# A change to a kernel

A Trainium2 kernel in raw Bass. Each change is traced through the code before it is run; then its result is given, and at the end why.

## The inputs

From the reference program:

~~~python
kernel_name = 'mk_decoder_postln_d1_seqx_r8_ba56e5'
~~~

The reference program's inputs, by name, type and shape:

~~~text
x: float32 [16, 128, 128]
ctx_1024: float32 [16, 128, 128]
L0_attn_W_in: float32 [512, 128]
L0_attn_b_in: float32 [512]
L0_attn_conv_w: float32 [256, 1, 3]
L0_attn_conv_b: float32 [256]
L0_attn_W_x: float32 [96, 256]
L0_attn_W_dt: float32 [256, 64]
L0_attn_b_dt: float32 [256]
L0_attn_A_log: float32 [256, 16]
L0_attn_W_out: float32 [128, 256]
L0_attn_b_out: float32 [128]
L0_xattn_Wq: float32 [128, 128]
L0_xattn_Wk: float32 [128, 128]
L0_xattn_Wv: float32 [128, 128]
L0_xattn_Wo: float32 [128, 128]
L0_ffn_w1: float32 [128, 512]
L0_ffn_b1: float32 [512]
L0_ffn_w2: float32 [512, 128]
L0_ffn_b2: float32 [128]
~~~

## The kernel

This version passes the check below. Parts that the changes do not touch are left out, as marked.

~~~python
from contextlib import ExitStack
import concourse.bass as bass
from concourse import mybir
ALU = mybir.AluOpType
ACT = mybir.ActivationFunctionType
AX = mybir.AxisListType
F32 = mybir.dt.float32
BF16 = mybir.dt.bfloat16
PER_PAIR = {
    "xT_loaded": 16, "xtok_loaded": 16, "ctxT_loaded": 16, "out_stored": 16,
    "xc_psum": 1, "xc_sb": 2, "conv_a": 2, "conv_b": 2, "conv_done": 2, "u_ready": 1,
    "res_psum": 1, "res_biased": 1, "gate_ready": 1,
    "xp_psum": 1, "dlt_sb": 1, "bc_sb": 1, "z_psum": 1, "z_used": 4, "e_ready": 1, "w_ready": 1,
    "lnw_ready": 1, "corr_ready": 1, "log1p_ready": 1, "delta_part": 1, "delta_ready": 1, "du_ready": 1,
    "duT_psum": 1, "duT_sb": 1,
    "decay_ready": 32, "diag_ready": 8, "dbu_psum": 16, "state_ready": 16, "stateT_psum": 16, "y_acc": 32,
    "y_summed": 1, "y_gated": 1, "yT_psum": 1, "yT_sb": 1, "xbias_ready": 1, "proj_psum": 1,
    "sum1_ready": 1, "stats1": 2, "carried1": 1, "moments1": 2, "lnvar1": 1, "rguess1": 1, "newton1": 2, "rstd1": 1, "x1_ready": 2,
    "x1T_psum": 1, "x1T_sb": 1, "kv_psum": 1, "kT_sb": 1, "v_sb": 1, "q_psum": 1, "q_sb": 1,
    "kbd_ready": 8, "scores_psum": 8, "max_ready": 8, "nmax_ready": 8, "prob_ready": 32,
    "probT_psum": 8, "probT_sb": 8, "pv_psum": 8, "rsum_ready": 1, "ctx_ready": 1,
    "ctxv_psum": 1, "ctxv_sb": 1, "oproj_psum": 1,
# ... lines 23 to 28 left out
def decoder_kernel(nc, x, xT, ctxT, WinT, bin_conv, bin_gate, conv_w, conv_b, WxT, WdtT, b_dt, A_log, WoutT,
                   b_out, WqT, WkT, WvT, WoT, w1, b1, w2, b2, ident_in, mask_in, headmask_in, out):
    NB, L, D = x.shape
    P = 128
    NBLK = 2
    DI = NBLK * P
    NST = A_log.shape[2]
    RANK = WdtT.shape[0]
    CHUNK = 32
    PB = 2
    T = PB * L
    NP = NB // PB
    NG = NST // 4
    UNITS = NG * PB
    H, HD = 16, 8
    HG = H // 4
    NF = w1.shape[1] // P
    SCALE = float(HD) ** -0.5
    EPS = 1e-5
    FIX = 256.0
    RND = 1.5 * 2.0 ** 23
    KNOT = 64.0
    RND_KNOT = RND * KNOT
    assert L == P and D == P and DI == 256 and NP % 2 == 0
    with ExitStack() as ctx:
        def sb(name, shape, dt=F32):
            return ctx.enter_context(nc.sbuf_tensor(name, shape, dt))
        def bank(name):
            return ctx.enter_context(nc.psum_tensor(name, [P, 512], F32))
        S = {n: ctx.enter_context(nc.semaphore(n)) for n in PER_PAIR}
        weights_loaded = ctx.enter_context(nc.semaphore("weights_loaded"))
        consts_ready = ctx.enter_context(nc.semaphore("consts_ready"))
        zeros_ready = ctx.enter_context(nc.semaphore("zeros_ready"))
        aexp_ready = ctx.enter_context(nc.semaphore("aexp_ready"))
        def due(name, i, count):
            return i * PER_PAIR[name] + count
        def known(i):
            return isinstance(i, int)
# ... lines 67 to 77 left out
        Wout_sb = sb("Wout_sb", [P, NBLK, D])
        bout_sb = sb("bout_sb", [P, D])
        Wq_sb = sb("Wq_sb", [P, D])
        Wk_sb = sb("Wk_sb", [P, D])
        Wv_sb = sb("Wv_sb", [P, D])
        Wo_sb = sb("Wo_sb", [P, D])
# ... lines 84 to 89 left out
        ident = sb("ident", [P, P])
# ... lines 91 to 101 left out
        xbias = sb("xbias", [P, PB, D])
        ctxT_sb = sb("ctxT_sb", [P, T])
# ... lines 104 to 109 left out
        gate = [sb(f"gate{k}", [P, PB, DI]) for k in range(2)]
        dlt_sb = sb("dlt_sb", [RANK, T])
        bc = [sb(f"bc{k}", [P, PB, 2 * NST]) for k in range(2)]
# ... lines 113 to 119 left out
        delta = [sb(f"delta{k}", [P, NBLK, T]) for k in range(2)]
        du = sb("du", [P, NBLK, T])
        duT = [sb(f"duT{k}", [P, PB, DI]) for k in range(2)]
        decay = sb("decay", [P, NBLK, NG, PB, 4, L])
        diag = [sb(f"diag{k}", [P, 4, L]) for k in range(2)]
# ... lines 125 to 128 left out
        yT_sb = sb("yT_sb", [P, NBLK, T])
        sum1, sum2, sum3 = (sb(f"sum{k}", [P, PB, D]) for k in (1, 2, 3))
        x1, x2, x3 = (sb(f"x{k}", [P, PB, D]) for k in (1, 2, 3))
# ... lines 132 to 136 left out
        rstd = {k: sb(f"rstd_{k}", [P, PB]) for k in (1, 2, 3)}
        x1T_sb = sb("x1T_sb", [P, T])
        kT_sb = sb("kT_sb", [P, T])
        q_sb = sb("q_sb", [P, T])
        kbd = sb("kbd", [P, PB, H, L])
        vaug = sb("vaug", [P, PB, H, HD + 1])
        smax = sb("smax", [P, 8, 4])
        nmax = sb("nmax", [P, 8, 4])
        prob = [sb(f"prob{k}", [P, 4, L]) for k in range(2)]
        probT = [sb(f"probT{k}", [P, 4, L]) for k in range(2)]
        rsum = sb("rsum", [P, PB, H])
        ctxv = sb("ctxv", [P, PB, H, HD])
        ctxvT = sb("ctxvT", [P, T])
        x2T_sb = sb("x2T_sb", [P, T])
# ... lines 151 to 157 left out
        hq = sb("hq", [P, NF, T])
        fo = sb("fo", [P, PB, D])
        fr = sb("fr", [P, PB, D])
        DB = bank("DB")
        HT = [bank("HT0"), bank("HT1")]
        PM = bank("PM")
        SC = [bank("SC0"), bank("SC1")]
        PT = bank("PT")
        PO = bank("PO")
        loads = [
            (Win_sb[:], WinT), (bconv_in[:], bin_conv), (bgate_in[:], bin_gate.partition_broadcast(P)),
            (cw_sb[:], conv_w), (cb_sb[:], conv_b), (Wx_sb[:], WxT), (Wdt_sb[:], WdtT), (bdt_sb[:], b_dt),
# ... lines 170 to 174 left out
        ALL_WEIGHTS = 16 * len(loads)
        CONSTS = 5
        ZEROS = 7
        x_pairs = x.rearrange("(g b) t c -> g t b c", b=PB)
        out_pairs = out.rearrange("(g b) t c -> g t b c", b=PB)
        SLOTS = 3 * UNITS
        ATT = [37 + j + j // 3 for j in range(8)]
        def plan(*steps):
            slots = {}
            for place, name, arg in steps:
                slots.setdefault(place % SLOTS, []).append((place // SLOTS, name, arg))
            return slots
        def run(eng, steps, unit, do):
            def turn(i, par):
                for n in range(UNITS):
                    for part in range(3):
                        if not known(i) or 0 <= i < NP:
                            unit(i, par, n, part)
                        for lag, name, arg in steps.get(3 * n + part, []):
                            if not known(i) or 0 <= i - lag < NP:
                                do(name, arg, i - lag, (par + lag) % 2)
            for i in (-1, 0, 1, 2):
                turn(i, i % 2)
            with eng.Fori(0, (NP - 4) // 2) as g:
                turn(2 * g + 3, 1)
                turn(2 * g + 4, 0)
            for i in (NP - 1, NP, NP + 1):
                turn(i, i % 2)
        block = ctx.enter_context(nc.Block())
        @block.sync
        def _(sp):
            def load_xT(i):
                if not known(i) or i > 0:
                    sp.wait_ge(S["res_psum"], due("res_psum", i - 1, 1))
                sp.dma_start(xT_sb[:].rearrange("p (g t) -> p g t", g=1),
                             xT[:, bass.ds(i, 1), :]).then_inc(S["xT_loaded"], 16)
            def load_xtok(i):
                if not known(i) or i > 0:
                    sp.wait_ge(S["xbias_ready"], due("xbias_ready", i - 1, 1))
                sp.dma_start(xtok[:].rearrange("p (g b) c -> p g b c", g=1),
                             x_pairs[bass.ds(i, 1)].rearrange("g t b c -> t g b c")).then_inc(S["xtok_loaded"], 16)
            def load_ctxT(i):
                if not known(i) or i > 0:
                    sp.wait_ge(S["kv_psum"], due("kv_psum", i - 1, 1))
                sp.dma_start(ctxT_sb[:].rearrange("p (g t) -> p g t", g=1),
                             ctxT[:, bass.ds(i, 1), :]).then_inc(S["ctxT_loaded"], 16)
            def store(i):
                sp.wait_ge(S["x3_ready"], due("x3_ready", i, 2))
                sp.dma_start(out_pairs[bass.ds(i, 1)].rearrange("g t b c -> t g b c"),
                             x3[:].rearrange("p (g b) c -> p g b c", g=1)).then_inc(S["out_stored"], 16)
            def turn(i):
                if not known(i) or i + 2 < NP:
                    load_xT(i + 2)
                if not known(i) or 0 < i < NP:
                    load_xtok(i)
                    load_ctxT(i)
                if not known(i) or i >= 2:
                    store(i - 2)
            load_xT(0)
            for dst, src in loads:
                sp.dma_start(dst, src).then_inc(weights_loaded, 16)
            load_xtok(0)
            load_ctxT(0)
            for i in (-1, 0, 1, 2):
                turn(i)
            with sp.Fori(3, NP - 2) as i:
                turn(i)
            for i in range(NP - 2, NP + 2):
                turn(i)
            sp.wait_ge(S["out_stored"], 16 * NP)
        @block.tensor
        def _(pe):
# ... lines 247 to 249 left out
            def input_terms(i, par, n, db):
                pe.wait_ge(S["duT_sb"], due("duT_sb", i, 1))
                pe.wait_ge(S["diag_ready"], due("diag_ready", i, n + 1))
                if n > 0 or db > 0:
                    pe.wait_ge(S["state_ready"], due("state_ready", i, 2 * n + db))
                elif not known(i) or i > 0:
                    pe.wait_ge(S["state_ready"], due("state_ready", i - 1, 16))
                mm(DB[:], duT[par][:, n % PB, db * P:(db + 1) * P], diag[n % 2][:].rearrange("p a t -> p (a t)"),
                   start=True, stop=True).then_inc(S["dbu_psum"], 1)
            def transpose_states(i, n):
                pe.wait_ge(S["state_ready"], due("state_ready", i, 2 * n + 2))
                for k in range(2):
                    if n > 0:
                        pe.wait_ge(S["y_acc"], due("y_acc", i, 4 * (n - 1) + 2 * k + 2))
                    elif not known(i) or i > 0:
                        pe.wait_ge(S["y_acc"], due("y_acc", i - 1, 28 + 2 * k + 2))
                    for m in range(2):
                        for db in range(NBLK):
                            last = pe.transpose(HT[k][:, (2 * m + db) * P:(2 * m + db + 1) * P],
                                                state[n % 2][:, db, 2 * k + m, :], ident[:])
                    last.then_inc(S["stateT_psum"], 1)
            def unit(i, par, n, part):
                if part == 0:
                    input_terms(i, par, n, 1)
                elif part == 1 and n + 1 < UNITS:
                    input_terms(i, par, n + 1, 0)
                elif part == 2:
                    transpose_states(i, n)
            def do(step, arg, i, par):
                if step == "terms":
                    input_terms(i, par, 0, 0)
                if step == "xc":
                    pe.wait_ge(S["xT_loaded"], due("xT_loaded", i, 16))
                    if not known(i) or i >= 4:
                        pe.wait_ge(S["ffn_biased"], due("ffn_biased", i - 4, 1))
                    elif i >= 1:
                        pe.wait_ge(S["duT_sb"], due("duT_sb", i - 1, 1))
# ... lines 287 to 290 left out
                if step == "res":
                    pe.wait_ge(S["xc_sb"], due("xc_sb", i, 2))
                    for b in range(PB):
                        last = mm(PM[:, b * DI:(b + 1) * DI], xT_sb[:, b * L:(b + 1) * L], Win_sb[:, DI:2 * DI],
                                  start=True, stop=True)
                    last.then_inc(S["res_psum"], 1)
                if step == "xp":
                    pe.wait_ge(S["u_ready"], due("u_ready", i, 1))
                    pe.wait_ge(S["res_biased"], due("res_biased", i, 1))
                    for db in range(NBLK):
                        mm(PM[0:RANK, 0:T], Wx_sb[:, db, 0:RANK], u_sb[:, db, :], start=(db == 0), stop=(db == 1))
                    for b in range(PB):
# ... lines 303 to 312 left out
                    last.then_inc(S["z_psum"], 1)
                if step == "duT":
                    pe.wait_ge(S["du_ready"], due("du_ready", i, 1))
                    pe.wait_ge(S["z_used"], due("z_used", i, 4))
                    for b in range(PB):
                        for db in range(NBLK):
                            last = pe.transpose(PM[:, (2 * b + db) * P:(2 * b + db + 1) * P],
                                                du[:, db, b * L:(b + 1) * L], ident[:])
                    last.then_inc(S["duT_psum"], 1)
                if step == "yT":
                    pe.wait_ge(S["y_gated"], due("y_gated", i, 1))
                    if not known(i) or i > 0:
                        pe.wait_ge(S["probT_sb"], due("probT_sb", i - 1, 8))
                    for db in range(NBLK):
                        for b in range(PB):
                            last = pe.transpose(PT[:, (2 * db + b) * P:(2 * db + b + 1) * P],
                                                yg[:, b, db * P:(db + 1) * P], ident[:])
                    last.then_inc(S["yT_psum"], 1)
                if step == "proj":
                    pe.wait_ge(S["yT_sb"], due("yT_sb", i, 1))
                    for b in range(PB):
                        for db in range(NBLK):
                            last = mm(PT[:, b * D:(b + 1) * D], yT_sb[:, db, b * L:(b + 1) * L], Wout_sb[:, db, :],
                                      start=(db == 0), stop=(db == 1))
                    last.then_inc(S["proj_psum"], 1)
                if step == "kv":
                    pe.wait_ge(S["ctxT_loaded"], due("ctxT_loaded", i, 16))
                    pe.wait_ge(S["sum1_ready"], due("sum1_ready", i, 1))
                    mm(PT[:, 0:T], Wk_sb[:], ctxT_sb[:], start=True, stop=True)
                    for b in range(PB):
                        last = mm(PT[:, T + b * D:T + (b + 1) * D], ctxT_sb[:, b * L:(b + 1) * L], Wv_sb[:],
                                  start=True, stop=True)
                    last.then_inc(S["kv_psum"], 1)
                if step == "x1T":
                    pe.wait_ge(S["x1_ready"], due("x1_ready", i, 2))
                    pe.wait_ge(S["kT_sb"], due("kT_sb", i, 1))
                    pe.wait_ge(S["v_sb"], due("v_sb", i, 1))
                    for b in range(PB):
                        last = pe.transpose(PT[:, b * L:(b + 1) * L], x1[:, b, :], ident[:])
                    last.then_inc(S["x1T_psum"], 1)
                if step == "q":
                    pe.wait_ge(S["x1T_sb"], due("x1T_sb", i, 1))
                    mm(PT[:, 0:T], Wq_sb[:], x1T_sb[:], start=True, stop=True).then_inc(S["q_psum"], 1)
                if step == "scores":
                    j, (b, hg) = arg, divmod(arg, HG)
                    pe.wait_ge(S["q_sb"], due("q_sb", i, 1))
                    pe.wait_ge(S["kbd_ready"], due("kbd_ready", i, j + 1))
                    if j >= 2:
                        pe.wait_ge(S["prob_ready"], due("prob_ready", i, 4 * (j - 1)))
                    elif not known(i) or i > 0:
                        pe.wait_ge(S["h_scaled"], due("h_scaled", i - 1, 2 * j + 2))
                    mm(SC[j % 2][:], q_sb[:, b * L:(b + 1) * L],
# ... lines 365 to 368 left out
                if step == "probT":
                    j = arg
                    pe.wait_ge(S["prob_ready"], due("prob_ready", i, 4 * j + 4))
                    if j > 0:
                        pe.wait_ge(S["probT_sb"], due("probT_sb", i, j))
                    for h in range(4):
                        last = pe.transpose(PT[:, h * L:(h + 1) * L], prob[j % 2][:, h, :], ident[:])
                    last.then_inc(S["probT_psum"], 1)
                if step == "pv":
                    j, (b, hg) = arg, divmod(arg, HG)
                    pe.wait_ge(S["probT_sb"], due("probT_sb", i, j + 1))
                    if j == 0 and (not known(i) or i > 0):
                        pe.wait_ge(S["x2T_sb"], due("x2T_sb", i - 1, 1))
                    for h in range(4):
                        c = (b * H + 4 * hg + h) * (HD + 1)
                        last = mm(PO[:, c:c + HD + 1], probT[j % 2][:, h, :], vaug[:, b, 4 * hg + h, :],
                                  start=True, stop=True)
                    last.then_inc(S["pv_psum"], 1)
                if step == "ctxvT":
                    pe.wait_ge(S["ctx_ready"], due("ctx_ready", i, 1))
                    for b in range(PB):
                        last = pe.transpose(PO[:, b * L:(b + 1) * L], ctxv[:, b].rearrange("p h e -> p (h e)"), ident[:])
                    last.then_inc(S["ctxv_psum"], 1)
                if step == "oproj":
                    pe.wait_ge(S["ctxv_sb"], due("ctxv_sb", i, 1))
                    for b in range(PB):
                        last = mm(PO[:, b * D:(b + 1) * D], ctxvT[:, b * L:(b + 1) * L], Wo_sb[:], start=True, stop=True)
                    last.then_inc(S["oproj_psum"], 1)
                if step == "x2T":
                    pe.wait_ge(S["x2_ready"], due("x2_ready", i, 2))
                    for b in range(PB):
                        last = pe.transpose(PO[:, b * L:(b + 1) * L], x2[:, b, :], ident[:])
                    last.then_inc(S["x2T_psum"], 1)
                if step == "hidden":
                    k = arg
                    pe.wait_ge(S["x2T_sb"], due("x2T_sb", i, 1))
                    pe.wait_ge(S["prob_ready"], due("prob_ready", i, 28 + 4 * k))
                    for m in range(2):
                        f = 2 * k + m
                        last = mm(SC[k][:, m * T:(m + 1) * T], w1_sb[:, f * P:(f + 1) * P], x2T_sb[:],
                                  start=True, stop=True)
                    last.then_inc(S["h_psum"], 1)
                if step == "down":
                    b = arg
                    pe.wait_ge(S["hq_ready"], due("hq_ready", i, 1))
                    if not known(i) or i + 3 < NP:
                        pe.wait_ge(S["duT_sb"], due("duT_sb", i + 3, 1))
                    else:
                        pe.wait_ge(S["ffn_biased"], due("ffn_biased", i - 1, 1))
                    for f in range(NF):
                        last = mm(PM[:, b * D:(b + 1) * D], hq[:, f, b * L:(b + 1) * L], w2_sb[:, f, :],
                                  start=(f == 0), stop=(f == NF - 1))
                    last.then_inc(S["ffn_psum"], 1)
            run(pe, plan(
                (-24, "xc", 0), (-22, "res", 0), (-18, "xp", 0), (-16, "z", 0), (-8, "duT", 0), (-2, "terms", 0),
                (27, "yT", 0), (29, "proj", 0), (31, "kv", 0), (33, "x1T", 0), (35, "q", 0),
                *[(ATT[j], "scores", j) for j in range(8)],
                *[(ATT[j] + 2, "probT", j) for j in range(8)],
                *[(ATT[j] + 3, "pv", j) for j in range(8)],
                (51, "ctxvT", 0), (53, "oproj", 0), (57, "x2T", 0), (59, "hidden", 0), (60, "hidden", 1),
                (66, "down", 0), (67, "down", 1)), unit, do)
        @block.scalar
        def _(act):
            fn = act.activation
            EXP_LN = "natural_log_exp_and_others"
# ... lines 434 to 438 left out
            def rstd_guess(k, i):
                act.wait_ge(S[f"moments{k}"], due(f"moments{k}", i, 2))
                fn(lnvar[k][:], moments[k][:, :, 1], ACT.Ln, bias=eps_b[:, 0:1]).then_inc(S[f"lnvar{k}"], 1)
                act.wait_ge(S[f"lnvar{k}"], due(f"lnvar{k}", i, 1))
                fn(rguess[k][:], lnvar[k][:], ACT.Exp, scale=-0.5).then_inc(S[f"rguess{k}"], 1)
            def do(step, arg, i, par):
# ... lines 445 to 487 left out
                if step == "ln":
                    act.wait_ge(S["w_ready"], due("w_ready", i, 1))
                    fn(lw[:], wz[:], ACT.Ln).then_inc(S["lnw_ready"], 1)
                if step == "duT":
                    act.wait_ge(S["duT_psum"], due("duT_psum", i, 1))
                    fn(duT[par][:].rearrange("p b c -> p (b c)"), PM[:], ACT.Copy).then_inc(S["duT_sb"], 1)
                if step == "yT":
                    act.wait_ge(S["yT_psum"], due("yT_psum", i, 1))
                    fn(yT_sb[:].rearrange("p a t -> p (a t)"), PT[:], ACT.Copy).then_inc(S["yT_sb"], 1)
                if step == "rstd":
                    rstd_guess(arg, i)
                if step == "kv":
                    act.wait_ge(S["kv_psum"], due("kv_psum", i, 1))
                    fn(kT_sb[:], PT[:, 0:T], ACT.Copy).then_inc(S["kT_sb"], 1)
                    fn(vaug[:, :, :, 0:HD], PT[:, T:2 * T].rearrange("p (b h e) -> p b h e", b=PB, h=H),
                       ACT.Copy).then_inc(S["v_sb"], 1)
                if step == "x1T":
                    act.wait_ge(S["x1T_psum"], due("x1T_psum", i, 1))
                    fn(x1T_sb[:], PT[:, 0:T], ACT.Copy).then_inc(S["x1T_sb"], 1)
                if step == "q":
                    act.wait_ge(S["q_psum"], due("q_psum", i, 1))
                    fn(q_sb[:], PT[:, 0:T], ACT.Copy).then_inc(S["q_sb"], 1)
                if step == "prob":
                    j = arg
                    act.wait_ge(S["nmax_ready"], due("nmax_ready", i, j + 1))
                    for h in range(4):
                        fn(prob[j % 2][:, h, :], SC[j % 2][:, h * L:(h + 1) * L], ACT.Exp, bias=nmax[:, j, h:h + 1],
                           scale=SCALE).then_inc(S["prob_ready"], 1)
                if step == "probT":
                    j = arg
                    act.wait_ge(S["probT_psum"], due("probT_psum", i, j + 1))
                    if j >= 2:
                        act.wait_ge(S["pv_psum"], due("pv_psum", i, j - 1))
                    fn(probT[j % 2][:].rearrange("p h q -> p (h q)"), PT[:], ACT.Copy).then_inc(S["probT_sb"], 1)
                if step == "ctxvT":
                    act.wait_ge(S["ctxv_psum"], due("ctxv_psum", i, 1))
                    fn(ctxvT[:], PO[:, 0:T], ACT.Copy).then_inc(S["ctxv_sb"], 1)
                if step == "x2T":
                    act.wait_ge(S["x2T_psum"], due("x2T_psum", i, 1))
                    fn(x2T_sb[:], PO[:, 0:T], ACT.Copy).then_inc(S["x2T_sb"], 1)
                if step == "hidden":
                    k = arg
                    act.wait_ge(S["h_psum"], due("h_psum", i, k + 1))
# ... lines 531 to 534 left out
                if step == "gelu":
                    act.wait_ge(S["h_knot"], due("h_knot", i, 1))
                    fn(ga[:], hk[:], ACT.Gelu, bias=g_lo[:, 0:1], scale=1.0 / FIX).then_inc(S["gelu_lo"], 1)
                    fn(gb[:], hk[:], ACT.Gelu, bias=g_hi[:, 0:1], scale=1.0 / FIX).then_inc(S["gelu_hi"], 1)
                    act.preload_act_table_set(EXP_LN)
            run(act, plan(
                *[(6 * (ng - 1) + 3 * db + half, "decay", (ng, db, half))
                  for ng in range(NG) for db in range(NBLK) for half in range(2)],
                (-23, "xc_sb", 0), (-20, "silu", 0), (-17, "dlt", 0), (-15, "softplus", 0), (-13, "ln", 0),
                (-7, "duT", 0),
                (28, "yT", 0), (31, "rstd", 1), (32, "kv", 0), (34, "x1T", 0), (36, "q", 0),
                *[(ATT[j] + 1, "prob", j) for j in range(8)],
                *[(ATT[j] + 2, "probT", j) for j in range(8)],
                (52, "ctxvT", 0), (55, "rstd", 2), (58, "x2T", 0), (60, "hidden", 0), (61, "hidden", 1),
                (62, "gelu", 0), (69, "rstd", 3)), lambda *a: None, do)
        @block.gpsimd
        def _(gp):
            gp.memset(xcs[:], 0.0).then_inc(zeros_ready, 1)
            gp.memset(decay[:], 0.0).then_inc(zeros_ready, 1)
            gp.memset(vaug[:], 1.0).then_inc(zeros_ready, 1)
            gp.memset(eps_b[:], EPS).then_inc(zeros_ready, 1)
            gp.memset(ones_b[:], 1.0).then_inc(zeros_ready, 1)
# ... lines 557 to 560 left out
            def do(step, arg, i, par):
# ... lines 562 to 599 left out
                if step == "kbd":
                    b, hg = divmod(arg, HG)
                    gp.wait_ge(S["kT_sb"], due("kT_sb", i, 1))
                    gp.tensor_tensor(kbd[:, b, 4 * hg:4 * hg + 4, :],
                                     kT_sb[:, b * L:(b + 1) * L].unsqueeze(1).to_broadcast([P, 4, L]),
                                     hmask[:, 4 * hg:4 * hg + 4].unsqueeze(2).to_broadcast([P, 4, L]),
                                     ALU.mult).then_inc(S["kbd_ready"], 1)
            run(gp, plan(
                (-14, "softplus", 0), (-12, "delta", 0),
                *[(3 * n - 4, "diag", n) for n in range(UNITS)],
                (24, "xbias", 0), *[(33 + j, "kbd", j) for j in range(8)]), lambda *a: None, do)
        @block.vector
        def _(ve):
            tt, ts, stt = ve.tensor_tensor, ve.tensor_scalar, ve.scalar_tensor_tensor
            ve.wait_ge(weights_loaded, ALL_WEIGHTS)
            ts(b1s_sb[:], b1_sb[:], FIX, None, ALU.mult).then_inc(consts_ready, 1)
            ts(b2s_sb[:], b2_sb[:], FIX, None, ALU.mult).then_inc(consts_ready, 1)
            ve.tensor_copy(ident_h[:], ident[:]).then_inc(consts_ready, 1)
            ve.tensor_copy(mask_h[:], mask_f[:]).then_inc(consts_ready, 1)
            ve.wait_ge(aexp_ready, 1)
# ... lines 620 to 622 left out
            def moments_of(k, i, src):
                for b in range(PB):
                    ve.bn_stats(stats[k][:, b, :], src[:, b, :]).then_inc(S[f"stats{k}"], 1)
                ve.wait_ge(S[f"stats{k}"], due(f"stats{k}", i, 2))
                ve.memset(wait_carrier[:], 0.0).then_inc(S[f"carried{k}"], 1)
                for b in range(PB):
                    ve.bn_aggr(moments[k][:, b, :], stats[k][:, b, :]).then_inc(S[f"moments{k}"], 1)
# ... lines 630 to 642 left out
            def scan(i, n, db):
                ng, b = divmod(n, PB)
                ve.wait_ge(S["decay_ready"], due("decay_ready", i, 8 * ng + 4 * db + 4))
                if n >= 2:
                    ve.wait_ge(S["stateT_psum"], due("stateT_psum", i, 2 * (n - 2) + 2))
                elif not known(i) or i > 0:
                    ve.wait_ge(S["stateT_psum"], due("stateT_psum", i - 1, 2 * (n + 6) + 2))
                ve.wait_ge(S["dbu_psum"], due("dbu_psum", i, 2 * n + db + 1))
                ve.tensor_tensor_scan(state[n % 2][:, db].rearrange("p a t -> p (a t)"),
                                      decay[:, db, ng, b].rearrange("p a t -> p (a t)"), DB[:], 0.0,
                                      ALU.mult, ALU.add).then_inc(S["state_ready"], 1)
            def accumulate(i, par, n):
                ng, b = divmod(n, PB)
                for m in range(4):
                    ve.wait_ge(S["stateT_psum"], due("stateT_psum", i, 2 * n + m // 2 + 1))
                    src = HT[m // 2][:, (m % 2) * DI:(m % 2 + 1) * DI]
                    c = bc[par][:, b, NST + 4 * ng + m:NST + 4 * ng + m + 1]
                    dst = yacc[:, b, m % 2, :]
                    if ng == 0 and m < 2:
                        ts(dst, src, c, None, ALU.mult).then_inc(S["y_acc"], 1)
                    else:
                        ve.wait_ge(S["y_acc"], due("y_acc", i, 4 * n + m - 1 if m >= 2 else 4 * (n - 2) + m + 3))
                        stt(dst, src, c, dst, ALU.mult, ALU.add).then_inc(S["y_acc"], 1)
            def unit(i, par, n, part):
                if part < 2:
                    scan(i, n, part)
                elif n >= 1:
                    accumulate(i, par, n - 1)
            def do(step, arg, i, par):
# ... lines 672 to 693 left out
                if step == "gate":
                    accumulate(i, par, UNITS - 1)
                    ve.wait_ge(S["y_acc"], due("y_acc", i, 32))
                    tt(ysum[:], yacc[:, :, 0, :], yacc[:, :, 1, :], ALU.add).then_inc(S["y_summed"], 1)
                    ve.wait_ge(S["y_summed"], due("y_summed", i, 1))
                    ve.wait_ge(S["gate_ready"], due("gate_ready", i, 1))
                    tt(yg[:], ysum[:], gate[par][:], ALU.mult).then_inc(S["y_gated"], 1)
                if step == "sum1":
                    ve.wait_ge(S["proj_psum"], due("proj_psum", i, 1))
                    ve.wait_ge(S["xbias_ready"], due("xbias_ready", i, 1))
                    tt(sum1[:].rearrange("p b c -> p (b c)"), PT[:, 0:PB * D], xbias[:].rearrange("p b c -> p (b c)"),
                       ALU.add).then_inc(S["sum1_ready"], 1)
                    ve.wait_ge(S["sum1_ready"], due("sum1_ready", i, 1))
                    moments_of(1, i, sum1)
                if step == "x1":
                    normalise(1, i, sum1, x1)
                if step == "max":
# ... lines 711 to 714 left out
                    ve.wait_ge(S["max_ready"], due("max_ready", i, j + 1))
                    ts(nmax[:, j, :], smax[:, j, :], -SCALE, None, ALU.mult).then_inc(S["nmax_ready"], 1)
                if step == "ctxv":
                    ve.wait_ge(S["pv_psum"], due("pv_psum", i, 8))
                    o = PO[:, 0:PB * H * (HD + 1)].rearrange("p (b h e) -> p b h e", b=PB, h=H)
                    ve.reciprocal(rsum[:], o[:, :, :, HD]).then_inc(S["rsum_ready"], 1)
                    ve.wait_ge(S["rsum_ready"], due("rsum_ready", i, 1))
                    tt(ctxv[:], o[:, :, :, 0:HD], rsum[:].unsqueeze(3).to_broadcast([P, PB, H, HD]),
                       ALU.mult).then_inc(S["ctx_ready"], 1)
                if step == "sum2":
                    ve.wait_ge(S["oproj_psum"], due("oproj_psum", i, 1))
                    tt(sum2[:].rearrange("p b c -> p (b c)"), PO[:, 0:PB * D], x1[:].rearrange("p b c -> p (b c)"),
                       ALU.add).then_inc(S["sum2_ready"], 1)
                    ve.wait_ge(S["sum2_ready"], due("sum2_ready", i, 1))
                    moments_of(2, i, sum2)
                if step == "x2":
# ... lines 731 to 764 left out
                        ve.wait_ge(S["out_stored"], due("out_stored", i - 1, 16))
                    normalise(3, i, sum3, x3)
            run(ve, plan(
                (-22, "conv", 0), (-20, "res", 0), (-17, "bc", 0),
                (26, "gate", 0), (30, "sum1", 0), (32, "x1", 0),
                *[(ATT[j] + 1, "max", j) for j in range(8)],
                (50, "ctxv", 0), (54, "sum2", 0), (56, "x2", 0),
                (61, "knots", 0), (62, "frac", 0), (64, "slope", 0), (65, "interp", 0), (65, "hq", 0),
                (68, "sum3", 0), (70, "x3", 0)), unit, do)
def kernel(**inputs):
    import numpy as np
# ... lines 776 to 779 left out
    P = 128
    def cols(v):
        return v.reshape((v.shape[0] // P, P) + v.shape[1:]).swapaxes(0, 1)
    x, c = g["x"], g["ctx_1024"]
    NB, L, D = x.shape
    H, HD = 16, 8
# ... lines 786 to 814 left out
    for name, a in arrays.items():
        a = np.ascontiguousarray(a)
        feed[f"in_{name}"] = a
        args.append(nc.dram_tensor(f"in_{name}", a.shape, _mybir.dt.from_np(a.dtype), kind="ExternalInput").ap())
    out = nc.dram_tensor("out_x", x.shape, _mybir.dt.float32, kind="ExternalOutput").ap()
# ... lines 820 to 823 left out
~~~

## The check

Each version is built for the chip and then run in the instruction-level simulator with its race detector on. The run must end, and the outputs must be finite and agree with the reference within bounds. A version can fail by a data race, a semaphore race, a deadlock, NaN or inf, wrong values, a read of memory that it has not written, or a refusal by the build. The simulator fills memory that was never written with NaN and refuses most reads of bytes that still belong to an earlier tile. The race detector takes semaphore waits and drains, with what follows from them, as order. Queue order serves between TensorE's matmuls and transposes, except in the row-tile case below; on another engine it does not order a compute instruction's write after an earlier compute instruction's read, whatever the distance. It also counts as data races, when nothing orders them, two engines on one PSUM bank and 32-partition quadrant, reads included; two matmuls from different row tiles of one tiling mode into one bank and quadrant; and two Pool instructions in which different Q7 cores both read or both write the same 16 partitions, the cores being counted from each operand's start partition. A wait on an engine's compute instruction covers its earlier compute instructions. Most reads of SBUF or PSUM bytes last written under another tensor's name are refused, padding included.

## Change 1, to the kernel above

~~~diff
--- before.py
+++ after.py
@@ -158,12 +158,11 @@
         hq = sb("hq", [P, NF, T])
         fo = sb("fo", [P, PB, D])
         fr = sb("fr", [P, PB, D])
-        DB = bank("DB")
+        DB = [bank("DB0"), bank("DB1")]
         HT = [bank("HT0"), bank("HT1")]
+        SC = [bank("SC0"), bank("SC1")]
+        PX = bank("PX")
         PM = bank("PM")
-        SC = [bank("SC0"), bank("SC1")]
-        PT = bank("PT")
-        PO = bank("PO")
         loads = [
             (Win_sb[:], WinT), (bconv_in[:], bin_conv), (bgate_in[:], bin_gate.partition_broadcast(P)),
             (cw_sb[:], conv_w), (cb_sb[:], conv_b), (Wx_sb[:], WxT), (Wdt_sb[:], WdtT), (bdt_sb[:], b_dt),
@@ -178,7 +177,7 @@
         x_pairs = x.rearrange("(g b) t c -> g t b c", b=PB)
         out_pairs = out.rearrange("(g b) t c -> g t b c", b=PB)
         SLOTS = 3 * UNITS
-        ATT = [37 + j + j // 3 for j in range(8)]
+        ATT = [38 + j + j // 3 for j in range(8)]
         def plan(*steps):
             slots = {}
             for place, name, arg in steps:
@@ -250,11 +249,11 @@
             def input_terms(i, par, n, db):
                 pe.wait_ge(S["duT_sb"], due("duT_sb", i, 1))
                 pe.wait_ge(S["diag_ready"], due("diag_ready", i, n + 1))
-                if n > 0 or db > 0:
-                    pe.wait_ge(S["state_ready"], due("state_ready", i, 2 * n + db))
+                if n > 0:
+                    pe.wait_ge(S["state_ready"], due("state_ready", i, 2 * (n - 1) + db + 1))
                 elif not known(i) or i > 0:
-                    pe.wait_ge(S["state_ready"], due("state_ready", i - 1, 16))
-                mm(DB[:], duT[par][:, n % PB, db * P:(db + 1) * P], diag[n % 2][:].rearrange("p a t -> p (a t)"),
+                    pe.wait_ge(S["state_ready"], due("state_ready", i - 1, 14 + db + 1))
+                mm(DB[db][:], duT[par][:, n % PB, db * P:(db + 1) * P], diag[n % 2][:].rearrange("p a t -> p (a t)"),
                    start=True, stop=True).then_inc(S["dbu_psum"], 1)
             def transpose_states(i, n):
                 pe.wait_ge(S["state_ready"], due("state_ready", i, 2 * n + 2))
@@ -269,15 +268,13 @@
                                                 state[n % 2][:, db, 2 * k + m, :], ident[:])
                     last.then_inc(S["stateT_psum"], 1)
             def unit(i, par, n, part):
-                if part == 0:
-                    input_terms(i, par, n, 1)
-                elif part == 1 and n + 1 < UNITS:
-                    input_terms(i, par, n + 1, 0)
+                if part < 2 and n + 1 < UNITS:
+                    input_terms(i, par, n + 1, part)
                 elif part == 2:
                     transpose_states(i, n)
             def do(step, arg, i, par):
                 if step == "terms":
-                    input_terms(i, par, 0, 0)
+                    input_terms(i, par, 0, arg)
                 if step == "xc":
                     pe.wait_ge(S["xT_loaded"], due("xT_loaded", i, 16))
                     if not known(i) or i >= 4:
@@ -296,7 +293,10 @@
                     last.then_inc(S["res_psum"], 1)
                 if step == "xp":
                     pe.wait_ge(S["u_ready"], due("u_ready", i, 1))
-                    pe.wait_ge(S["res_biased"], due("res_biased", i, 1))
+                    if not known(i) or i >= 3:
+                        pe.wait_ge(S["sum2_ready"], due("sum2_ready", i - 3, 1))
+                    else:
+                        pe.wait_ge(S["res_biased"], due("res_biased", i, 1))
                     for db in range(NBLK):
                         mm(PM[0:RANK, 0:T], Wx_sb[:, db, 0:RANK], u_sb[:, db, :], start=(db == 0), stop=(db == 1))
                     for b in range(PB):
@@ -313,7 +313,10 @@
                     last.then_inc(S["z_psum"], 1)
                 if step == "duT":
                     pe.wait_ge(S["du_ready"], due("du_ready", i, 1))
-                    pe.wait_ge(S["z_used"], due("z_used", i, 4))
+                    if not known(i) or i >= 3:
+                        pe.wait_ge(S["x2T_sb"], due("x2T_sb", i - 3, 1))
+                    else:
+                        pe.wait_ge(S["z_used"], due("z_used", i, 4))
                     for b in range(PB):
                         for db in range(NBLK):
                             last = pe.transpose(PM[:, (2 * b + db) * P:(2 * b + db + 1) * P],
@@ -322,25 +325,25 @@
                 if step == "yT":
                     pe.wait_ge(S["y_gated"], due("y_gated", i, 1))
                     if not known(i) or i > 0:
-                        pe.wait_ge(S["probT_sb"], due("probT_sb", i - 1, 8))
+                        pe.wait_ge(S["ctx_ready"], due("ctx_ready", i - 1, 1))
                     for db in range(NBLK):
                         for b in range(PB):
-                            last = pe.transpose(PT[:, (2 * db + b) * P:(2 * db + b + 1) * P],
+                            last = pe.transpose(PX[:, (2 * db + b) * P:(2 * db + b + 1) * P],
                                                 yg[:, b, db * P:(db + 1) * P], ident[:])
                     last.then_inc(S["yT_psum"], 1)
                 if step == "proj":
                     pe.wait_ge(S["yT_sb"], due("yT_sb", i, 1))
                     for b in range(PB):
                         for db in range(NBLK):
-                            last = mm(PT[:, b * D:(b + 1) * D], yT_sb[:, db, b * L:(b + 1) * L], Wout_sb[:, db, :],
+                            last = mm(PX[:, b * D:(b + 1) * D], yT_sb[:, db, b * L:(b + 1) * L], Wout_sb[:, db, :],
                                       start=(db == 0), stop=(db == 1))
                     last.then_inc(S["proj_psum"], 1)
                 if step == "kv":
                     pe.wait_ge(S["ctxT_loaded"], due("ctxT_loaded", i, 16))
                     pe.wait_ge(S["sum1_ready"], due("sum1_ready", i, 1))
-                    mm(PT[:, 0:T], Wk_sb[:], ctxT_sb[:], start=True, stop=True)
+                    mm(PX[:, 0:T], Wk_sb[:], ctxT_sb[:], start=True, stop=True)
                     for b in range(PB):
-                        last = mm(PT[:, T + b * D:T + (b + 1) * D], ctxT_sb[:, b * L:(b + 1) * L], Wv_sb[:],
+                        last = mm(PX[:, T + b * D:T + (b + 1) * D], ctxT_sb[:, b * L:(b + 1) * L], Wv_sb[:],
                                   start=True, stop=True)
                     last.then_inc(S["kv_psum"], 1)
                 if step == "x1T":
@@ -348,17 +351,17 @@
                     pe.wait_ge(S["kT_sb"], due("kT_sb", i, 1))
                     pe.wait_ge(S["v_sb"], due("v_sb", i, 1))
                     for b in range(PB):
-                        last = pe.transpose(PT[:, b * L:(b + 1) * L], x1[:, b, :], ident[:])
+                        last = pe.transpose(PX[:, b * L:(b + 1) * L], x1[:, b, :], ident[:])
                     last.then_inc(S["x1T_psum"], 1)
                 if step == "q":
                     pe.wait_ge(S["x1T_sb"], due("x1T_sb", i, 1))
-                    mm(PT[:, 0:T], Wq_sb[:], x1T_sb[:], start=True, stop=True).then_inc(S["q_psum"], 1)
+                    mm(PX[:, 0:T], Wq_sb[:], x1T_sb[:], start=True, stop=True).then_inc(S["q_psum"], 1)
                 if step == "scores":
                     j, (b, hg) = arg, divmod(arg, HG)
                     pe.wait_ge(S["q_sb"], due("q_sb", i, 1))
                     pe.wait_ge(S["kbd_ready"], due("kbd_ready", i, j + 1))
                     if j >= 2:
-                        pe.wait_ge(S["prob_ready"], due("prob_ready", i, 4 * (j - 1)))
+                        pe.wait_ge(S["probT_sb"], due("probT_sb", i, j - 1))
                     elif not known(i) or i > 0:
                         pe.wait_ge(S["h_scaled"], due("h_scaled", i - 1, 2 * j + 2))
                     mm(SC[j % 2][:], q_sb[:, b * L:(b + 1) * L],
@@ -369,40 +372,42 @@
                 if step == "probT":
                     j = arg
                     pe.wait_ge(S["prob_ready"], due("prob_ready", i, 4 * j + 4))
-                    if j > 0:
-                        pe.wait_ge(S["probT_sb"], due("probT_sb", i, j))
                     for h in range(4):
-                        last = pe.transpose(PT[:, h * L:(h + 1) * L], prob[j % 2][:, h, :], ident[:])
+                        last = pe.transpose(SC[j % 2][:, h * L:(h + 1) * L], prob[j % 2][:, h, :], ident[:])
                     last.then_inc(S["probT_psum"], 1)
                 if step == "pv":
                     j, (b, hg) = arg, divmod(arg, HG)
                     pe.wait_ge(S["probT_sb"], due("probT_sb", i, j + 1))
-                    if j == 0 and (not known(i) or i > 0):
-                        pe.wait_ge(S["x2T_sb"], due("x2T_sb", i - 1, 1))
                     for h in range(4):
                         c = (b * H + 4 * hg + h) * (HD + 1)
-                        last = mm(PO[:, c:c + HD + 1], probT[j % 2][:, h, :], vaug[:, b, 4 * hg + h, :],
+                        last = mm(PX[:, c:c + HD + 1], probT[j % 2][:, h, :], vaug[:, b, 4 * hg + h, :],
                                   start=True, stop=True)
                     last.then_inc(S["pv_psum"], 1)
                 if step == "ctxvT":
                     pe.wait_ge(S["ctx_ready"], due("ctx_ready", i, 1))
+                    if not known(i) or i + 3 < NP:
+                        pe.wait_ge(S["res_biased"], due("res_biased", i + 3, 1))
+                    else:
+                        pe.wait_ge(S["ffn_biased"], due("ffn_biased", i - 1, 1))
                     for b in range(PB):
-                        last = pe.transpose(PO[:, b * L:(b + 1) * L], ctxv[:, b].rearrange("p h e -> p (h e)"), ident[:])
+                        last = pe.transpose(PM[:, b * L:(b + 1) * L], ctxv[:, b].rearrange("p h e -> p (h e)"), ident[:])
                     last.then_inc(S["ctxv_psum"], 1)
                 if step == "oproj":
                     pe.wait_ge(S["ctxv_sb"], due("ctxv_sb", i, 1))
                     for b in range(PB):
-                        last = mm(PO[:, b * D:(b + 1) * D], ctxvT[:, b * L:(b + 1) * L], Wo_sb[:], start=True, stop=True)
+                        last = mm(PM[:, b * D:(b + 1) * D], ctxvT[:, b * L:(b + 1) * L], Wo_sb[:], start=True, stop=True)
                     last.then_inc(S["oproj_psum"], 1)
                 if step == "x2T":
                     pe.wait_ge(S["x2_ready"], due("x2_ready", i, 2))
+                    if not known(i) or i + 3 < NP:
+                        pe.wait_ge(S["z_used"], due("z_used", i + 3, 4))
                     for b in range(PB):
-                        last = pe.transpose(PO[:, b * L:(b + 1) * L], x2[:, b, :], ident[:])
+                        last = pe.transpose(PM[:, b * L:(b + 1) * L], x2[:, b, :], ident[:])
                     last.then_inc(S["x2T_psum"], 1)
                 if step == "hidden":
                     k = arg
                     pe.wait_ge(S["x2T_sb"], due("x2T_sb", i, 1))
-                    pe.wait_ge(S["prob_ready"], due("prob_ready", i, 28 + 4 * k))
+                    pe.wait_ge(S["probT_sb"], due("probT_sb", i, 7 + k))
                     for m in range(2):
                         f = 2 * k + m
                         last = mm(SC[k][:, m * T:(m + 1) * T], w1_sb[:, f * P:(f + 1) * P], x2T_sb[:],
@@ -413,19 +418,18 @@
                     pe.wait_ge(S["hq_ready"], due("hq_ready", i, 1))
                     if not known(i) or i + 3 < NP:
                         pe.wait_ge(S["duT_sb"], due("duT_sb", i + 3, 1))
-                    else:
-                        pe.wait_ge(S["ffn_biased"], due("ffn_biased", i - 1, 1))
                     for f in range(NF):
                         last = mm(PM[:, b * D:(b + 1) * D], hq[:, f, b * L:(b + 1) * L], w2_sb[:, f, :],
                                   start=(f == 0), stop=(f == NF - 1))
                     last.then_inc(S["ffn_psum"], 1)
             run(pe, plan(
-                (-24, "xc", 0), (-22, "res", 0), (-18, "xp", 0), (-16, "z", 0), (-8, "duT", 0), (-2, "terms", 0),
-                (27, "yT", 0), (29, "proj", 0), (31, "kv", 0), (33, "x1T", 0), (35, "q", 0),
-                *[(ATT[j], "scores", j) for j in range(8)],
+                (-24, "xc", 0), (-22, "res", 0), (-17, "xp", 0), (-15, "z", 0), (-8, "duT", 0),
+                (-3, "terms", 0), (-2, "terms", 1),
+                (28, "yT", 0), (30, "proj", 0), (32, "kv", 0), (34, "x1T", 0), (36, "q", 0),
                 *[(ATT[j] + 2, "probT", j) for j in range(8)],
                 *[(ATT[j] + 3, "pv", j) for j in range(8)],
-                (51, "ctxvT", 0), (53, "oproj", 0), (57, "x2T", 0), (59, "hidden", 0), (60, "hidden", 1),
+                *[(ATT[j], "scores", j) for j in range(8)],
+                (52, "ctxvT", 0), (54, "oproj", 0), (58, "x2T", 0), (60, "hidden", 0), (61, "hidden", 1),
                 (66, "down", 0), (67, "down", 1)), unit, do)
         @block.scalar
         def _(act):
@@ -493,20 +497,20 @@
                     fn(duT[par][:].rearrange("p b c -> p (b c)"), PM[:], ACT.Copy).then_inc(S["duT_sb"], 1)
                 if step == "yT":
                     act.wait_ge(S["yT_psum"], due("yT_psum", i, 1))
-                    fn(yT_sb[:].rearrange("p a t -> p (a t)"), PT[:], ACT.Copy).then_inc(S["yT_sb"], 1)
+                    fn(yT_sb[:].rearrange("p a t -> p (a t)"), PX[:], ACT.Copy).then_inc(S["yT_sb"], 1)
                 if step == "rstd":
                     rstd_guess(arg, i)
                 if step == "kv":
                     act.wait_ge(S["kv_psum"], due("kv_psum", i, 1))
-                    fn(kT_sb[:], PT[:, 0:T], ACT.Copy).then_inc(S["kT_sb"], 1)
-                    fn(vaug[:, :, :, 0:HD], PT[:, T:2 * T].rearrange("p (b h e) -> p b h e", b=PB, h=H),
+                    fn(kT_sb[:], PX[:, 0:T], ACT.Copy).then_inc(S["kT_sb"], 1)
+                    fn(vaug[:, :, :, 0:HD], PX[:, T:2 * T].rearrange("p (b h e) -> p b h e", b=PB, h=H),
                        ACT.Copy).then_inc(S["v_sb"], 1)
                 if step == "x1T":
                     act.wait_ge(S["x1T_psum"], due("x1T_psum", i, 1))
-                    fn(x1T_sb[:], PT[:, 0:T], ACT.Copy).then_inc(S["x1T_sb"], 1)
+                    fn(x1T_sb[:], PX[:, 0:T], ACT.Copy).then_inc(S["x1T_sb"], 1)
                 if step == "q":
                     act.wait_ge(S["q_psum"], due("q_psum", i, 1))
-                    fn(q_sb[:], PT[:, 0:T], ACT.Copy).then_inc(S["q_sb"], 1)
+                    fn(q_sb[:], PX[:, 0:T], ACT.Copy).then_inc(S["q_sb"], 1)
                 if step == "prob":
                     j = arg
                     act.wait_ge(S["nmax_ready"], due("nmax_ready", i, j + 1))
@@ -518,13 +522,13 @@
                     act.wait_ge(S["probT_psum"], due("probT_psum", i, j + 1))
                     if j >= 2:
                         act.wait_ge(S["pv_psum"], due("pv_psum", i, j - 1))
-                    fn(probT[j % 2][:].rearrange("p h q -> p (h q)"), PT[:], ACT.Copy).then_inc(S["probT_sb"], 1)
+                    fn(probT[j % 2][:].rearrange("p h q -> p (h q)"), SC[j % 2][:], ACT.Copy).then_inc(S["probT_sb"], 1)
                 if step == "ctxvT":
                     act.wait_ge(S["ctxv_psum"], due("ctxv_psum", i, 1))
-                    fn(ctxvT[:], PO[:, 0:T], ACT.Copy).then_inc(S["ctxv_sb"], 1)
+                    fn(ctxvT[:], PM[:, 0:T], ACT.Copy).then_inc(S["ctxv_sb"], 1)
                 if step == "x2T":
                     act.wait_ge(S["x2T_psum"], due("x2T_psum", i, 1))
-                    fn(x2T_sb[:], PO[:, 0:T], ACT.Copy).then_inc(S["x2T_sb"], 1)
+                    fn(x2T_sb[:], PM[:, 0:T], ACT.Copy).then_inc(S["x2T_sb"], 1)
                 if step == "hidden":
                     k = arg
                     act.wait_ge(S["h_psum"], due("h_psum", i, k + 1))
@@ -540,13 +544,13 @@
             run(act, plan(
                 *[(6 * (ng - 1) + 3 * db + half, "decay", (ng, db, half))
                   for ng in range(NG) for db in range(NBLK) for half in range(2)],
-                (-23, "xc_sb", 0), (-20, "silu", 0), (-17, "dlt", 0), (-15, "softplus", 0), (-13, "ln", 0),
+                (-23, "xc_sb", 0), (-20, "silu", 0), (-16, "dlt", 0), (-14, "softplus", 0), (-12, "ln", 0),
                 (-7, "duT", 0),
-                (28, "yT", 0), (31, "rstd", 1), (32, "kv", 0), (34, "x1T", 0), (36, "q", 0),
+                (29, "yT", 0), (32, "rstd", 1), (33, "kv", 0), (35, "x1T", 0), (37, "q", 0),
                 *[(ATT[j] + 1, "prob", j) for j in range(8)],
                 *[(ATT[j] + 2, "probT", j) for j in range(8)],
-                (52, "ctxvT", 0), (55, "rstd", 2), (58, "x2T", 0), (60, "hidden", 0), (61, "hidden", 1),
-                (62, "gelu", 0), (69, "rstd", 3)), lambda *a: None, do)
+                (53, "ctxvT", 0), (56, "rstd", 2), (59, "x2T", 0), (61, "hidden", 0), (62, "hidden", 1),
+                (63, "gelu", 0), (69, "rstd", 3)), lambda *a: None, do)
         @block.gpsimd
         def _(gp):
             gp.memset(xcs[:], 0.0).then_inc(zeros_ready, 1)
@@ -605,9 +609,9 @@
                                      hmask[:, 4 * hg:4 * hg + 4].unsqueeze(2).to_broadcast([P, 4, L]),
                                      ALU.mult).then_inc(S["kbd_ready"], 1)
             run(gp, plan(
-                (-14, "softplus", 0), (-12, "delta", 0),
-                *[(3 * n - 4, "diag", n) for n in range(UNITS)],
-                (24, "xbias", 0), *[(33 + j, "kbd", j) for j in range(8)]), lambda *a: None, do)
+                (-13, "softplus", 0), (-11, "delta", 0),
+                *[(3 * n - 5, "diag", n) for n in range(UNITS)],
+                (24, "xbias", 0), *[(34 + j, "kbd", j) for j in range(8)]), lambda *a: None, do)
         @block.vector
         def _(ve):
             tt, ts, stt = ve.tensor_tensor, ve.tensor_scalar, ve.scalar_tensor_tensor
@@ -649,7 +653,7 @@
                     ve.wait_ge(S["stateT_psum"], due("stateT_psum", i - 1, 2 * (n + 6) + 2))
                 ve.wait_ge(S["dbu_psum"], due("dbu_psum", i, 2 * n + db + 1))
                 ve.tensor_tensor_scan(state[n % 2][:, db].rearrange("p a t -> p (a t)"),
-                                      decay[:, db, ng, b].rearrange("p a t -> p (a t)"), DB[:], 0.0,
+                                      decay[:, db, ng, b].rearrange("p a t -> p (a t)"), DB[db][:], 0.0,
                                       ALU.mult, ALU.add).then_inc(S["state_ready"], 1)
             def accumulate(i, par, n):
                 ng, b = divmod(n, PB)
@@ -701,7 +705,7 @@
                 if step == "sum1":
                     ve.wait_ge(S["proj_psum"], due("proj_psum", i, 1))
                     ve.wait_ge(S["xbias_ready"], due("xbias_ready", i, 1))
-                    tt(sum1[:].rearrange("p b c -> p (b c)"), PT[:, 0:PB * D], xbias[:].rearrange("p b c -> p (b c)"),
+                    tt(sum1[:].rearrange("p b c -> p (b c)"), PX[:, 0:PB * D], xbias[:].rearrange("p b c -> p (b c)"),
                        ALU.add).then_inc(S["sum1_ready"], 1)
                     ve.wait_ge(S["sum1_ready"], due("sum1_ready", i, 1))
                     moments_of(1, i, sum1)
@@ -716,14 +720,14 @@
                     ts(nmax[:, j, :], smax[:, j, :], -SCALE, None, ALU.mult).then_inc(S["nmax_ready"], 1)
                 if step == "ctxv":
                     ve.wait_ge(S["pv_psum"], due("pv_psum", i, 8))
-                    o = PO[:, 0:PB * H * (HD + 1)].rearrange("p (b h e) -> p b h e", b=PB, h=H)
+                    o = PX[:, 0:PB * H * (HD + 1)].rearrange("p (b h e) -> p b h e", b=PB, h=H)
                     ve.reciprocal(rsum[:], o[:, :, :, HD]).then_inc(S["rsum_ready"], 1)
                     ve.wait_ge(S["rsum_ready"], due("rsum_ready", i, 1))
                     tt(ctxv[:], o[:, :, :, 0:HD], rsum[:].unsqueeze(3).to_broadcast([P, PB, H, HD]),
                        ALU.mult).then_inc(S["ctx_ready"], 1)
                 if step == "sum2":
                     ve.wait_ge(S["oproj_psum"], due("oproj_psum", i, 1))
-                    tt(sum2[:].rearrange("p b c -> p (b c)"), PO[:, 0:PB * D], x1[:].rearrange("p b c -> p (b c)"),
+                    tt(sum2[:].rearrange("p b c -> p (b c)"), PM[:, 0:PB * D], x1[:].rearrange("p b c -> p (b c)"),
                        ALU.add).then_inc(S["sum2_ready"], 1)
                     ve.wait_ge(S["sum2_ready"], due("sum2_ready", i, 1))
                     moments_of(2, i, sum2)
@@ -765,11 +769,11 @@
                         ve.wait_ge(S["out_stored"], due("out_stored", i - 1, 16))
                     normalise(3, i, sum3, x3)
             run(ve, plan(
-                (-22, "conv", 0), (-20, "res", 0), (-17, "bc", 0),
-                (26, "gate", 0), (30, "sum1", 0), (32, "x1", 0),
+                (-22, "conv", 0), (-21, "res", 0), (-16, "bc", 0),
+                (26, "gate", 0), (31, "sum1", 0), (33, "x1", 0),
                 *[(ATT[j] + 1, "max", j) for j in range(8)],
-                (50, "ctxv", 0), (54, "sum2", 0), (56, "x2", 0),
-                (61, "knots", 0), (62, "frac", 0), (64, "slope", 0), (65, "interp", 0), (65, "hq", 0),
+                (51, "ctxv", 0), (55, "sum2", 0), (57, "x2", 0),
+                (62, "knots", 0), (63, "frac", 0), (64, "slope", 0), (65, "interp", 0), (65, "hq", 0),
                 (68, "sum3", 0), (70, "x3", 0)), unit, do)
 def kernel(**inputs):
     import numpy as np
~~~

### Trace

1. Hunks in order.
- PSUM: `DB` becomes `DB0`, `DB1`; `PT` and `PO` become one bank `PX`; `PM`, `SC`, `HT` stay.
- `ATT` starts at 38.
- `input_terms`: bank `DB[db]`, new `state_ready` counts. `unit` issues both halves of n+1; "terms" takes db from `arg`.
- `xp` waits `sum2_ready(i-3)` and `duT` waits `x2T_sb(i-3)` for i >= 3.
- `yT`, `proj`, `kv`, `x1T`, `q`, `pv` write `PX`; `yT` waits `ctx_ready(i-1)`.
- `scores` waits `probT_sb`; `probT` goes to `SC[j % 2]`; `pv` loses its `x2T_sb` wait.
- `ctxvT`, `oproj`, `x2T` go to `PM` with `res_biased(i+3)`/`ffn_biased(i-1)` and `z_used(i+3)`. `hidden` waits `probT_sb` 7+k. `down` loses its tail wait.
- The ACT and VE reads follow the banks; plans shift on all four engines.

2. Space. The banks are DB0, DB1, HT0, HT1, SC0, SC1, PX, PM: eight of 2 KiB, exactly PSUM. SBUF is unchanged. Every new name is written by PE before its reader's semaphore is met. GpSimd gets no PSUM operand.

3. Schedule arithmetic. `y_acc` 32 and `state_ready` 16 give UNITS = 8, SLOTS = 24. A step at place q of pair i runs at time 24i+q, after the unit of that slot, and in plan order within the slot.

4. DB. PE issues (n,0) at 3n-3 and (n,1) at 3n-2, so `dbu_psum` is 2n+db+1, which is what `scan` waits for. Overwriting `DB[db]` needs scan(n-1,db), the increment numbered 2(n-1)+db+1: n=1, db=0 waits 1; n=7, db=1 waits 14. For n=0 the waits are 15 and 16 of pair i-1. Scan(i-1,7,0) runs at -3 and its matmul was at -6, so "terms" at -3 and -2 can be met. `duT_sb` comes at -7 and diag 0 at -5.

5. Do `duT[par]` and `diag` lose readers in time? `duT[par]` was last read by PE at 19-48 = -29, before the transpose at -8 whose `duT_psum` ACT awaits. Diag n is at 3n-5 and the matmuls of n-2 end at 3n-8, so any wait on those counts is for earlier work. The wait inside the diag step is left out; the meaning of `dbu_psum` counts has not moved.

6. PX within a pair: yT 28, ACT read 29; `proj` waits `yT_sb`; `kv` waits `sum1_ready`, the VE read; `x1T` waits `kT_sb` and `v_sb`; `q` waits `x1T_sb`. First `pv` at 41 overwrites the q columns: `scores` 0 at 38 has already made PE wait on `q_sb`. Pv 7 is at 50, `ctxv` reads at 51, and yT(i+1) at 52 waits `ctx_ready(i)`, attached to the second of the two VE reads. So each handover between engines on PX is waited. The `pv` matmuls use start=True in disjoint columns without accumulation; clearing bits of the bank does not clear data, as the Trainium skill's PSUM page states.

7. SC. For j: scores, VE max, ACT exp (waits `nmax_ready`), PE probT (waits `prob_ready` 4j+4), ACT copy, then scores j+2 waits `probT_sb` j+1 in its numbering: j=2 waits 1, j=5 waits 4, j=7 waits 6. Correct for each bank. `hidden` k=0 waits 7 (last SC0 copy, j=6), k=1 waits 8. Next pair's scores 0 and 1 wait `h_scaled` 2 and 4, from ACT at 61 and 62, i.e. 37 and 38 of the next pair, before 38 and 39.

8. Same-slot danger: can scores 2 block the work it waits for? ATT = 38,39,40,42,43,44,46,47. At slot 40 PE has probT 0 and scores 2. The plan now lists probT, pv, scores, so probT 0 is issued first. ACT at 40 does prob 1 (max 1 from scores 1 at 39), then copies probT 0, which meets the wait. Slot 44 repeats this with probT 3 and scores 5. For j=3, 4, 6, 7 the copies are at 41, 42, 45, 46, before 42, 43, 46, 47. No cycle.

9. `prob[j%2]` reuse: exp j follows max j, scores j and thus PE's probT j-2. `probT[j%2]` reuse: ACT waits `pv_psum` j-1; for j=2 pv 0 is at 41 and the copy at 42; for j=7 pv 5 is at 47 and the copy at 49.

10. PM, relative to pair i, with pair i-3 mixed in: xc -24, res -22, ctxvT -20, oproj -18, xp -17, z -15, x2T -14, duT -8, down -6 and -5. ctxvT(i-3) waits `res_biased(i)` from VE at -21. oproj waits `ctxv_sb`. xp waits `sum2_ready(i-3)`, attached to the VE read of PM; the dropped `res_biased` was already awaited by ctxvT. x2T waits `z_used(i,4)`; duT waits `x2T_sb(i-3)`; down waits `duT_sb(i)`; xc(i+1) waits `ffn_biased(i-3)`. Each reader is covered. The PE "z" waits and the dlt/bc bodies are left out, and both moved together by one slot.

11. Ends of PM. For pairs 0 to 2, xp and duT keep the old waits, since no attention output precedes them. xp(3) at 55 waits `sum2_ready(0)`: VE sum2(0) is at 55 and oproj(0) at 54. For i = NP-3, ctxvT waits `ffn_biased(NP-4)`, VE at 44 relative to i against 52. Then x2T follows `x2_ready`, behind sum2's read, and down follows `hq_ready`, behind `x2T_sb`. The removed tail wait of `down` is therefore made earlier by ctxvT. In the runtime loop, turns are 3 to NP-2; at lag 2 pairs run 1 to NP-4, so i+3 <= NP-1; at lag -1 xp pairs are 4 to NP-1. The untested branches are valid.

12. Deadlock over the mixed slots. Slot 3 on VE: res, then ctxv; res needs PE slot 2, ctxv needs pv 7 at slot 2. Slot 7: VE sum1, sum2 need PE slot 6; PE xp needs sum2. Slot 10: PE x2T waits `z_used`. The printed VE steps have none and the printed "ln" has none; GpSimd cannot read PSUM, so ACT "softplus" at slot 10 supplies it after z at slot 9, ahead of ACT x2T at 11. Slot 16: PE duT needs gp delta at 13, which follows ACT ln at 12. Slot 18: down needs duT at 17 and hq at 17. Every wait looks at an earlier slot or an already ordered same-slot item.

13. VE res now precedes ctxv, whose `rsum_ready` wait followed gate(i-2)'s read. If res writes `gate[par]`, did it rely on that? In the old code, pair 2's res at 28 had no earlier ctxv at all after gate(0) at 26, and no wait between covered that read. Its order, if needed, must be its own. The res body is left out.

14. Other buffers. `vaug` and `kT_sb` are rewritten after `kv_psum(i+1)`, later on PE than pv 7 and than scores 7, which awaited `kbd_ready` 8. kbd writes at 34+j follow `kT_sb` at 33, and scores(i-1) ended at 23 relative to i. x1(i+1) on VE follows the `sum2_ready(i)` wait, which covers the read of x1. The MLP chain keeps order: hidden 61/62, knots 62, gelu 63, slope 64, hq 65, down 66.

15. Weighing. The riskiest access is attention output sharing PM with the front of pair i+3. It is closed by `pe.wait_ge(S["sum2_ready"], due("sum2_ready", i - 3, 1))` and `pe.wait_ge(S["x2T_sb"], due("x2T_sb", i - 3, 1))`. The riskiest ordering, scores against probT, closes by the reordered plan. The forecast is a pass, with remaining doubt only in the left-out bodies of diag, res and softplus.

Verdict before the run: it passes the check (chance of passing: 90 in 100).

### Result

The version passed the check.

## Why change 1 passed

A near version deadlocked:

~~~text
DeadlockException: Deadlock detected!
simulate(): machine quiescent with 35 timeline(s) still parked — deadlock:
  core 0 I-2890: parked on SemWait { wait: SyncWait { sync_type: semaphore, id: 161, ant_name: Some("probT_psum"), wait_mode: sem_ge_imm, wait_value: Some(1), wait_reg: None }, receive_overhead_ns: 8 }
  core 0 I-4043: parked on SemWait { wait: SyncWait { sync_type: semaphore, id: 130, ant_name: Some("dbu_psum"), wait_mode: sem_ge_imm, wait_value: Some(32), wait_reg: None }, receive_overhead_ns: 35 }
[cut]
~~~

From that version to this one:

~~~diff
--- before.py
+++ after.py
@@ -427,7 +427,7 @@
                 (-3, "terms", 0), (-2, "terms", 1),
                 (28, "yT", 0), (30, "proj", 0), (32, "kv", 0), (34, "x1T", 0), (36, "q", 0),
-                *[(ATT[j], "scores", j) for j in range(8)],
                 *[(ATT[j] + 2, "probT", j) for j in range(8)],
                 *[(ATT[j] + 3, "pv", j) for j in range(8)],
+                *[(ATT[j], "scores", j) for j in range(8)],
                 (52, "ctxvT", 0), (54, "oproj", 0), (58, "x2T", 0), (60, "hidden", 0), (61, "hidden", 1),
                 (66, "down", 0), (67, "down", 1)), unit, do)
~~~

The easiest place to break is slot 40 of a pair. There `probT` 0 falls at `ATT[0] + 2` = 40 and `scores` 2 at `ATT[2]` = 40. The two now share `SC[0]`, so `scores` 2 waits `pe.wait_ge(S["probT_sb"], due("probT_sb", i, j - 1))`, that is, for ScalarE's copy of `probT` 0. That copy waits for `probT_psum` 1, which only the TensorE transpose raises.

TensorE takes its instructions in program order, and `plan` keeps steps of one slot in listing order. The passing version lists `*[(ATT[j], "scores", j) for j in range(8)]` after the `probT` and `pv` lists, so the transpose is issued before the wait. Slot 44 repeats the case with `probT` 3 and `scores` 5.

The near version lists `scores` first. TensorE then stops at `probT_sb` with the transpose behind it. The message shows the other side: I-2890 parked on `probT_psum` value 1, likely ScalarE's copy of pair 0, j = 0. I-4043, parked on `dbu_psum` 32, is likely a follower starved by the stopped TensorE queue; the cut message does not name its engine. The deciding rule comes from the code: a wait must not stand ahead, in its own queue, of the instruction that leads to its increment.

On a chip. No chip run of this version is shown, and a pass in the simulator leaves that open.

The trace in hindsight. The forecast was right. Step 8 decided it: it named slots 40 and 44, the reordered lists and the circle that the near version ran into. Step 13 has one false clause: in the old code a wait did cover the read of `gate[par]` by gate(0) at 26. The scan of pair 1, n = 1, db = 1 at slot 28 waited `dbu_psum` for a matmul that had itself waited, through `2 * n + db`, for the scan of n = 1, db = 0 at 27, which VectorE issued after gate(0). This scan runs in the unit of slot 28, ahead of pair 2's res. The new `state_ready` counts and the move of res to slot 27 take that cover away, so the old code does not show that res has an order of its own. Step 12 rests partly on left-out lines, since it infers that ScalarE's "softplus" supplies `z_used`. Steps 5, 10 and 13 leave the diag, dlt/bc and res bodies open. The pass settles for the simulator that these bodies give no race or deadlock after the shift, but not which line orders the reuse of `gate[par]`.

To carry over. When a change makes two steps share a PSUM bank and adds a wait for the evacuation of one before the other, list every slot where both fall on the same engine and check that the step leading to the awaited increment is issued first.
